# Second attention layer: reordered row evacuation, logits and maxima around the first half's weights, transposes for broadcasts, and PE clock-keeping matmuls

A Trainium2 kernel in raw Bass, reviewed for correctness before it was run.

## The reference

~~~python
import numpy as np
import jax
import jax.numpy as jnp
def _softmax(x, axis=-1):
    return jax.nn.softmax(x, axis=axis)
def _gelu(x):
    return jax.nn.gelu(x, approximate=True)
def _silu(x):
    return jax.nn.silu(x)
def _sigmoid(x):
    return jax.nn.sigmoid(x)
def _layernorm(x, axis=-1, eps=1e-05):
    m = jnp.mean(x, axis=axis, keepdims=True)
    v = jnp.var(x, axis=axis, keepdims=True)
    return (x - m) / jnp.sqrt(v + eps)
def _scatter_add(tgt, idx, src, axis=0):
    return tgt.at[idx].add(src)
def _segment_sum(src, seg, n):
    return jax.ops.segment_sum(src, seg, n)
kernel_name = 'mk_gnn_resnorm_d2_gnn_r8_a479c0'
def setup_inputs(seed: int=0):
    np.random.seed(seed)
    _w = jnp.asarray
    def _rec_inputs():
        import jax
        import jax.numpy as jnp
        _gk = jax.random.key(seed)
        x = -0.0001538 + 1 * jax.random.normal(jax.random.fold_in(_gk, 1), (1024, 768), jnp.float32)
        src = jax.random.randint(jax.random.fold_in(_gk, 2), (16384,), 0, 1024, jnp.int32)
        dst = jax.random.randint(jax.random.fold_in(_gk, 3), (16384,), 0, 1024, jnp.int32)
        _o = jnp.argsort(dst, stable=True)
        src = src[_o]
        dst = dst[_o]
        return (x, src, dst)
    x, src, dst = _rec_inputs()
    def _L0_gnn_setup():
        import jax, jax.numpy as jnp
        import numpy as np
        NEG_SLOPE = 0.2
        EPS = 1e-16
        N_NODES = 1024
        N_EDGES = 8192
        D_IN = 768
        D_HID = 768
        H1 = 8
        H2 = 1
        def gat_layer(x, W, a_s, a_d, b, edge_index, concat):
            n = x.shape[0]
            H, C = a_s.shape
            h = (x @ W).reshape(n, H, C)
            src, dst = (edge_index[0], edge_index[1])
            alpha_s = jnp.einsum('nhc,hc->nh', h, a_s)
            alpha_d = jnp.einsum('nhc,hc->nh', h, a_d)
            e = jax.nn.leaky_relu(alpha_s[src] + alpha_d[dst], NEG_SLOPE)
            m = jax.ops.segment_max(e, dst, num_segments=n)
            e = jnp.exp(e - m[dst])
            denom = jax.ops.segment_sum(e, dst, num_segments=n)
            alpha = e / (denom[dst] + EPS)
            msg = h[src] * alpha[:, :, None]
            out = jax.ops.segment_sum(msg, dst, num_segments=n)
            out = out.reshape(n, H * C) if concat else out.mean(axis=1)
            return out + b
        key = jax.random.key(seed)
        ks = jax.random.split(key, 10)
        x = jax.random.normal(ks[0], (N_NODES, D_IN), dtype=jnp.float32)
        edge_list = jax.random.randint(ks[1], (2, N_EDGES), 0, N_NODES, dtype=jnp.int32)
        s = 0.05
        W1 = jax.random.normal(ks[2], (D_IN, H1 * D_HID), dtype=jnp.float32) * s
        a_src1 = jax.random.normal(ks[3], (H1, D_HID), dtype=jnp.float32) * s
        a_dst1 = jax.random.normal(ks[4], (H1, D_HID), dtype=jnp.float32) * s
        b1 = jnp.zeros((H1 * D_HID,), dtype=jnp.float32)
        W2 = jax.random.normal(ks[5], (H1 * D_HID, H2 * D_HID), dtype=jnp.float32) * s
        a_src2 = jax.random.normal(ks[6], (H2, D_HID), dtype=jnp.float32) * s
        a_dst2 = jax.random.normal(ks[7], (H2, D_HID), dtype=jnp.float32) * s
        b2 = jnp.zeros((H2 * D_HID,), dtype=jnp.float32)
        return {'x': x, 'W1': W1, 'a_src1': a_src1, 'a_dst1': a_dst1, 'b1': b1, 'W2': W2, 'a_src2': a_src2, 'a_dst2': a_dst2, 'b2': b2, 'edge_list': edge_list}
    _L0_gnn_all = _L0_gnn_setup()
    _L0_gnn_in = {k: v for k, v in _L0_gnn_all.items() if k in ('W1', 'a_src1', 'a_dst1', 'b1', 'W2', 'a_src2', 'a_dst2', 'b2')}
    del _L0_gnn_all
    def _L1_gnn_setup():
        import jax, jax.numpy as jnp
        import numpy as np
        N_NODES = 1250
        D = 768
        N_EDGES = 20000
        def gcn_conv(x, W, b, src, dst, n_nodes):
            h = x @ W
            deg = jax.ops.segment_sum(jnp.ones_like(dst, dtype=h.dtype), dst, num_segments=n_nodes)
            dinv = jnp.where(deg > 0, jax.lax.rsqrt(deg), 0.0)
            norm = dinv[src] * dinv[dst]
            msgs = h[src] * norm[:, None]
            out = jax.ops.segment_sum(msgs, dst, num_segments=n_nodes)
            return out + b
        def add_self_loops(edge_index, n_nodes):
            loop = jnp.arange(n_nodes, dtype=edge_index.dtype)
            src = jnp.concatenate([edge_index[0], loop])
            dst = jnp.concatenate([edge_index[1], loop])
            return (src, dst)
        key = jax.random.key(seed)
        k1, k2, k3, k4 = jax.random.split(key, 4)
        x = jax.random.normal(k1, (N_NODES, D), dtype=jnp.float32)
        edge_index = jax.random.randint(k2, (2, N_EDGES), 0, N_NODES, dtype=jnp.int32)
        glorot = float(np.sqrt(6.0 / (D + D)))
        W1 = jax.random.uniform(k3, (D, D), jnp.float32, -glorot, glorot)
        W2 = jax.random.uniform(k4, (D, D), jnp.float32, -glorot, glorot)
        b1 = jnp.zeros((D,), jnp.float32)
        b2 = jnp.zeros((D,), jnp.float32)
        return {'x': x, 'W1': W1, 'b1': b1, 'W2': W2, 'b2': b2, 'edge_index': edge_index}
    _L1_gnn_all = _L1_gnn_setup()
    _L1_gnn_in = {k: v for k, v in _L1_gnn_all.items() if k in ('W1', 'b1', 'W2', 'b2')}
    del _L1_gnn_all
    return {'x': x, 'src': src, 'dst': dst, 'L0_gnn_W1': _L0_gnn_in['W1'], 'L0_gnn_a_src1': _L0_gnn_in['a_src1'], 'L0_gnn_a_dst1': _L0_gnn_in['a_dst1'], 'L0_gnn_b1': _L0_gnn_in['b1'], 'L0_gnn_W2': _L0_gnn_in['W2'], 'L0_gnn_a_src2': _L0_gnn_in['a_src2'], 'L0_gnn_a_dst2': _L0_gnn_in['a_dst2'], 'L0_gnn_b2': _L0_gnn_in['b2'], 'L1_gnn_W1': _L1_gnn_in['W1'], 'L1_gnn_b1': _L1_gnn_in['b1'], 'L1_gnn_W2': _L1_gnn_in['W2'], 'L1_gnn_b2': _L1_gnn_in['b2']}
def reference(x, src, dst, L0_gnn_W1, L0_gnn_a_src1, L0_gnn_a_dst1, L0_gnn_b1, L0_gnn_W2, L0_gnn_a_src2, L0_gnn_a_dst2, L0_gnn_b2, L1_gnn_W1, L1_gnn_b1, L1_gnn_W2, L1_gnn_b2):
    import jax
    import jax.numpy as jnp
    def _L0_gnn_ref(x, W1, a_src1, a_dst1, b1, W2, a_src2, a_dst2, b2, edge_list):
        import jax, jax.numpy as jnp
        import numpy as np
        NEG_SLOPE = 0.2
        EPS = 1e-16
        N_NODES = 1024
        N_EDGES = 8192
        D_IN = 768
        D_HID = 768
        H1 = 8
        H2 = 1
        def gat_layer(x, W, a_s, a_d, b, edge_index, concat):
            n = x.shape[0]
            H, C = a_s.shape
            h = (x @ W).reshape(n, H, C)
            src, dst = (edge_index[0], edge_index[1])
            alpha_s = jnp.einsum('nhc,hc->nh', h, a_s)
            alpha_d = jnp.einsum('nhc,hc->nh', h, a_d)
            e = jax.nn.leaky_relu(alpha_s[src] + alpha_d[dst], NEG_SLOPE)
            m = jax.ops.segment_max(e, dst, num_segments=n)
            e = jnp.exp(e - m[dst])
            denom = jax.ops.segment_sum(e, dst, num_segments=n)
            alpha = e / (denom[dst] + EPS)
            msg = h[src] * alpha[:, :, None]
            out = jax.ops.segment_sum(msg, dst, num_segments=n)
            out = out.reshape(n, H * C) if concat else out.mean(axis=1)
            return out + b
        h = gat_layer(x, W1, a_src1, a_dst1, b1, edge_list, concat=True)
        h = jax.nn.elu(h)
        out = gat_layer(h, W2, a_src2, a_dst2, b2, edge_list, concat=True)
        return out
    def _L1_gnn_ref(x, W1, b1, W2, b2, edge_index):
        import jax, jax.numpy as jnp
        import numpy as np
        N_NODES = 1250
        D = 768
        N_EDGES = 20000
        def gcn_conv(x, W, b, src, dst, n_nodes):
            h = x @ W
            deg = jax.ops.segment_sum(jnp.ones_like(dst, dtype=h.dtype), dst, num_segments=n_nodes)
            dinv = jnp.where(deg > 0, jax.lax.rsqrt(deg), 0.0)
            norm = dinv[src] * dinv[dst]
            msgs = h[src] * norm[:, None]
            out = jax.ops.segment_sum(msgs, dst, num_segments=n_nodes)
            return out + b
        def add_self_loops(edge_index, n_nodes):
            loop = jnp.arange(n_nodes, dtype=edge_index.dtype)
            src = jnp.concatenate([edge_index[0], loop])
            dst = jnp.concatenate([edge_index[1], loop])
            return (src, dst)
        n = x.shape[0]
        src, dst = add_self_loops(edge_index, n)
        h = gcn_conv(x, W1, b1, src, dst, n)
        h = jax.nn.relu(h)
        out = gcn_conv(h, W2, b2, src, dst, n)
        return out
    edge_index = jnp.stack([src, dst])
    x = _layernorm(x + _L0_gnn_ref(x, L0_gnn_W1, L0_gnn_a_src1, L0_gnn_a_dst1, L0_gnn_b1, L0_gnn_W2, L0_gnn_a_src2, L0_gnn_a_dst2, L0_gnn_b2, edge_index), axis=-1)
    x = _layernorm(x + _L1_gnn_ref(x, L1_gnn_W1, L1_gnn_b1, L1_gnn_W2, L1_gnn_b2, edge_index), axis=-1)
    return x
_drawn_inputs = setup_inputs
def setup_inputs(seed=0):
    import zlib
    import numpy as np
    out = dict(_drawn_inputs(seed))
    spreads = {'L0_gnn_b1': (0.0, 0.1),
     'L0_gnn_b2': (0.0, 0.1),
     'L1_gnn_b1': (0.0, 0.1),
     'L1_gnn_b2': (0.0, 0.1)}
    factors = {}
    for name, (base, spread) in spreads.items():
        noise = np.random.default_rng([zlib.crc32(name.encode()), seed]).standard_normal(out[name].shape)
        drawn = base * np.exp(spread * noise) if base else spread * noise
        out[name] = jnp.asarray(drawn.astype(out[name].dtype))
    for name, factor in factors.items():
        out[name] = (out[name] * factor).astype(out[name].dtype)
    return out
~~~

## The kernel before

This version passed the check below.

Parts that the change does not touch are left out, as marked.

~~~python
import concourse.bass as bass
from concourse import mybir
from contextlib import ExitStack
F32 = mybir.dt.float32
F32R = mybir.dt.float32r
BF16 = mybir.dt.bfloat16
F16 = mybir.dt.float16
I16 = mybir.dt.int16
I32 = mybir.dt.int32
ALU = mybir.AluOpType
ACT = mybir.ActivationFunctionType
AX = mybir.AxisListType
P = 128
N = 1024
NB = N // P
D = 768
FB = D // P
HC = D // 2
H = 8
E = 16384
ET = E // P
HALF = N // 2
HNB = HALF // P
LN_EPS = 1e-5
DEN_EPS = 1e-16
SLOPE = 0.2
EXACT_COUNT = 4096.0
NOT_LINKED = -1e30
LOWEST = -3.0e38
RAW, PARTS = 3, 4
SBUF_FROM = 16512
SBUF_TO = 229344
def split_products(nc, out, stationary, moving, first, last, grouped=True):
    (sh, sl), (mh, ml) = stationary, moving
    nc.tensor.matmul(out, sh, mh, start=first, stop=False, skip_group_check=not grouped)
    nc.tensor.matmul(out, sh, ml, start=False, stop=False, skip_group_check=not grouped)
    return nc.tensor.matmul(out, sl, mh, start=False, stop=last, skip_group_check=not grouped)
def gnn_resnorm(nc, x, src, dst, gat_w1, gat_a_src1, gat_a_dst1, gat_b1, gat_w2, gat_a_src2, gat_a_dst2, gat_b2,
                gcn_w1, gcn_b1, gcn_w2, gcn_b2, out):
    ctx = ExitStack()
    def sem(name):
        return nc.alloc_semaphore(name=name)
    with ctx:
# ... lines 44 to 64 left out
        FREE = place[0]
        psum = ctx.enter_context(nc.psum_tensor("psum", [P, 8 * 512], F32))
        banks = [psum[:, 512 * i:512 * (i + 1)] for i in range(8)]
        logits_d = nc.dram_tensor("logits_scratch", [H * NB, P], F32, kind="Internal").ap()
        expo_d = nc.dram_tensor("expo_scratch", [2 * HNB, P], F32, kind="Internal").ap()
        dinv_d = nc.dram_tensor("dinv_scratch", [NB, P], F32, kind="Internal").ap()
        mask_d = nc.dram_tensor("mask_scratch", [P, NB * N], BF16, kind="Internal").ap()
        h_d = nc.dram_tensor("h_scratch", [H * FB, P, NB, 2, P], F32, kind="Internal").ap()
        logits2_d = nc.dram_tensor("logits2_scratch", [HNB, P], F32, kind="Internal").ap()
        expo2_d = nc.dram_tensor("expo2_scratch", [2 * HNB, P], F32, kind="Internal").ap()
        h2_d = nc.dram_tensor("h2_scratch", [N, D], F32, kind="Internal").ap()
        x1_d = nc.dram_tensor("x1_scratch", [N, D], F32, kind="Internal").ap()
# ... lines 77 to 88 left out
CW = 512
QN = H * D // CW
WD = 64
NW = N // WD
TG = 8
FIRM = 8
SLOTS = FIRM + 2
EP = ET // 2
U = 2 * H
def graph_and_layers(nc, sem, put, psum, banks, t):
# ... lines 99 to 169 left out
    psum_rows = put("psum_rows", 135168, [P, HALF], F32)
    rden = put("rden", 137216, [P, HALF], F32)
    w2r = put("w2r", 139264, [P, 3, D], F32)
    rows = [put("rows0", 148480, [P, 2, D], F32), put("rows1", 120832, [P, 2, D], F32)]
    he = put("he", 155648, [P, 2, HALF], F32)
    hr = put("hr", 159744, [P, 2, HALF], F32)
    top_junk = put("top_junk", 163840, [P, N], BF16)
    hc = [put(f"hc{i}", 165888 + 8192 * i, [P, NB, 2, P], F32R) for i in range(3)]
    DX = D + 2
    p2h = [put("p2h0", 0, [P, NB, HALF], F32R), put("p2h1", 102400, [P, NB, HALF], F32R)]
    p2l = [put("p2l0", 16384, [P, NB, HALF], F32R), put("p2l1", 118784, [P, NB, HALF], F32R)]
    e1b = put("e1b", 32768, [P, 2, HALF], F32)
    e2b = put("e2b", 36864, [P, 2, HALF], F32)
    pfb = put("pfb", 40960, [P, 2, HALF], F32)
    expo_row = put("expo_row", 45056, [P, 2, HALF], F32)
    gh = [put("gh0", 49152, [P, HNB, DX], F32R), put("gh1", 163904, [P, HNB, DX], F32R)]
    gl = [put("gl0", 61472, [P, HNB, DX], F32R), put("gl1", 176224, [P, HNB, DX], F32R)]
    h2r = put("h2r", 73792, [P, HNB, D], F32)
    h2_late = put("h2_late", 73792, [P, 2, D], F32)
    logit_row = [put("logit_row0", 86080, [P, HALF], F32), put("logit_row1", 88128, [P, HALF], F32)]
    a2_bc = put("a2_bc", 90176, [P, 2, D], F32)
    junk2 = [put("junk2_0", 96320, [P, D], BF16), put("junk2_1", 97856, [P, D], BF16)]
    logit2 = put("logit2", 99392, [P, 2, NB], F32)
    logit2_02 = put("logit2_02", 99456, [P, NB], F32)
    top_early = put("top_early", 99488, [P, NB], F32)
    top2 = put("top2", 99520, [P, NB], F32)
    expo2 = put("expo2", 99552, [P, 2, 2, HNB], F32)
    rden2 = put("rden2", 99616, [P, NB], F32)
    stats = put("stats1", 99648, [P, NB, 2, 6], F32)
    moments = put("moments1", 100032, [P, NB, 2], F32)
    root = put("root1", 100096, [P, NB], F32)
    shift = put("shift1", 100128, [P, NB], F32)
    mask2 = put("mask2", 120832, [P, NB, N], BF16)
    edges_in, rows_ready, const_g, const_v, const_c = (sem(n) for n in ("edges_in", "rows_ready", "const_g", "const_v", "const_c"))
    x_in = [sem(f"x_in{i}") for i in range(2)]
    key_int, key_made, keyT_full, low_out, key_out = (sem(n) for n in ("key_int", "key_made", "keyT_full", "low_out", "key_out"))
    span_done, touch_full, range_done = sem("span_done"), sem("touch_full"), sem("range_done")
# ... lines 207 to 232 left out
    a2_in, mask2_in, one_done = sem("a2_in"), sem("mask2_in"), sem("one_done")
    h2_in = [sem(f"h2_in{i}") for i in range(2)]
    g_hi, g_lo, late_out, logit2_sum = (sem(n) for n in ("g_hi", "g_lo", "late_out", "logit2_sum"))
    row_full, row_out, top2_sum = sem("row_full"), sem("row_out"), sem("top2_sum")
    expo2_step, expo2_full = sem("expo2_step"), sem("expo2_full")
    xb = [sem(f"xb{i}") for i in range(2)]
    agg_full, bank_free, agg_step, norm_step, norm_root = (sem(n) for n in ("agg_full", "bank_free", "agg_step", "norm_step", "norm_root"))
    x1_normed, sx_hi, sx_lo, c_hi, c_loops = (sem(n) for n in ("x1_normed", "sx_hi", "sx_lo", "c_hi", "c_loops"))
    x1_out = [sem(f"x1_out{i}") for i in range(2)]
    conv_sync, conv_gpsimd, conv_scalar, conv_vector, conv_tensor = graph_convolution(
        nc, put, banks, t, list(hot_ready + hot_free), agg_full, x1_normed, x1_out, sx_hi, sx_lo, bank_free, c_hi, c_loops)
    LATER = U * NB
    def block_rows(c):
        at = 3 * CW * (c // 2) + D * (c % 2)
        return psum[:, at:at + D]
    def pieces(c):
        return ((0, CW), (CW, D)) if c % 2 == 0 else ((0, D - CW), (D - CW, D))
    LOGITS2 = [(b, 0) for b in range(HNB)] + [(b, 1) for b in range(HNB)] + [(b, 0) for b in range(HNB, NB)] + [(b, 1) for b in range(HNB, NB)]
    def logits2_by(b, k):
        return LOGITS2.index((b, k)) + 1
    STEPS = QN * NB
    XG = 2 * FB
    XA = 4
    BLOCK_AT = {(b // 2, 1 + 4 * (b % 2)): b for b in range(NB)}
    MASK_AT = {(b // 2, 3 + 4 * (b % 2)): b for b in range(NB)}
    LOGITS_AT = {3 * m + 4: m for m in range(3)}
    def segments(q):
        if q % 3 == 0:
            return [(2 * (q // 3), 0, 0, CW)]
        if q % 3 == 1:
            return [(2 * (q // 3), 1, 0, CW // 2), (2 * (q // 3) + 1, 0, CW // 2, CW)]
        return [(2 * (q // 3) + 1, 1, 0, CW)]
    parts_before = [0]
    for q in range(QN):
        for b in range(NB):
            parts_before.append(parts_before[-1] + 2 * len(segments(q)))
    def mask_of(b):
# ... lines 270 to 278 left out
    with nc.Block() as block:
        @block.sync
        def _(sp):
# ... lines 282 to 292 left out
            def save_exponents(v):
                sp.wait_ge(expo_step, 4 * v + 4)
                if v >= 1:
                    sp.wait_ge(expo_in, 16 * v)
                sp.dma_start(expo_d.rearrange("k p -> p k"), expo[:, :, :].rearrange("p k c -> p (k c)"), allow_slow_non_contiguous=True).then_inc(expo_saved, 16)
            def spread_exponents(v):
                sp.wait_ge(expo_saved, 16 * (v + 1))
# ... lines 300 to 377 left out
            for u in range(U):
# ... lines 379 to 388 left out
                for k in range(FB):
# ... lines 390 to 410 left out
                    if u == U - 1 and k == 3:
                        sp.wait_ge(logit2_sum, logits2_by(HNB - 1, 0))
                        sp.dma_start(logits2_d.rearrange("b p -> p b"), logit2[:, 0, 0:HNB], allow_slow_non_contiguous=True).then_inc(logits_out, 16)
                        sp.wait_ge(logits_out, 80)
                        sp.dma_start(logit_row[0][:, :], logits2_d.rearrange("b p -> (b p)").partition_broadcast(P)).then_inc(row_in, 16)
# ... lines 416 to 433 left out
            sp.wait_ge(expo2_step, 12)
            sp.dma_start(expo2_d.rearrange("k p -> p k"), expo2[:, 1, :, :].rearrange("p k c -> p (k c)"), allow_slow_non_contiguous=True).then_inc(expo_saved, 16)
            sp.wait_ge(expo_saved, 16 * (U + 1))
            sp.wait_ge(ex_done, U * FB)
            sp.dma_start(expo_row[:, :, :].rearrange("p k n -> p (k n)"), expo2_d.rearrange("k p -> (k p)").partition_broadcast(P)).then_inc(expo_in, 16)
            load_x(1)
            sp.wait_ge(logit2_sum, 4 * HNB)
            sp.wait_ge(top2_sum, 2 * NB)
            sp.wait_ge(dinv_out, 16)
            conv_sync(sp)
        @block.gpsimd
        def _(pool):
            nc.gpsimd.iota(lane_i[:, :], pattern=[[1, NB * WD]], base=0, channel_multiplier=0).then_inc(const_g, 1)
            nc.gpsimd.iota(pair_i[:, :], pattern=[[1, EP], [0, 2]], base=0, channel_multiplier=0).then_inc(const_g, 1)
            nc.gpsimd.iota(win_i[:, :], pattern=[[WD, NW]], base=0, channel_multiplier=0).then_inc(const_g, 1)
            nc.gpsimd.memset(ident[:, :], 0.0).then_inc(const_g, 1)
            pool.wait_ge(const_g, 4)
            nc.gpsimd.affine_select(out=ident[:, :], in_=ident[:, :], compare_op=ALU.not_equal, fill=1.0, base=0,
# ... lines 452 to 476 left out
        def _(act):
# ... lines 478 to 498 left out
            for w in range(NW):
                act.wait_ge(count_full, w + 1)
                nc.scalar.copy(countT[:, :, w * WD:(w + 1) * WD], count_bank(w)[:, :].rearrange("p (s d) -> p s d", s=NB)).then_inc(count_out, 1)
                if w < XA:
                    x_high(2 * XA + w)
# ... lines 504 to 507 left out
            def main_high(n):
                act.wait_ge(main_full, n + 1)
                if n >= 4:
                    act.wait_ge(h_saved[n % 4], 16 * (n // 4))
                nc.scalar.copy(st[n % 4][:, :, 0, :], banks[n % 6][:, :].rearrange("p (g c) -> p g c", g=4)).then_inc(main_hi, 1)
            def exponentials(v, i):
                if i == 0:
# ... lines 515 to 520 left out
            def weight_high(v, i):
# ... lines 522 to 524 left out
                elif i == 0 and v >= 2:
                    act.wait_ge(a_full, (v - 1) * FB)
                nc.scalar.copy(ph[v % 2][:, i, :], pf[:, i % 2, :]).then_inc(p_hi, 1)
            for q in range(QN):
                for b in range(NB):
# ... lines 530 to 556 left out
                    if (q, b) == (5, 2):
                        act.wait_ge(dinvT_full, 1)
                        nc.scalar.copy(dinvT[:, :], banks[7][0:NB, 0:P]).then_inc(dinvT_done, 1)
            weight_high(0, NB - 1)
            def second_high(g):
# ... lines 562 to 564 left out
                elif g >= 3:
                    act.wait_ge(c_used, g - 2)
                nc.scalar.copy(w2h[:, g % 3, :], w2r[:, g % 3, :]).then_inc(w2_hi, 1)
            def bend(g):
                act.wait_ge(a_out, g + 1)
# ... lines 570 to 579 left out
            def leave(i):
                for c in range(2):
                    nc.scalar.copy(rows[i][:, c, :], block_rows(2 * i + c)).then_inc(rows_out, 1)
            def sum_high(v):
                act.wait_ge(p_sum, v * 7 + 7)
                if v == 0:
                    act.wait_ge(main_full, STEPS)
                if v == H + 1:
                    act.wait_ge(rows_saved[1], 16)
                nc.scalar.copy(psum_h[:, :], psum_rows[:, :]).then_inc(sum_hi, 1)
            def early_high(b):
                act.wait_ge(h2_in[b // 2], 16)
                nc.scalar.copy(gh[0][:, b, 0:D], h2r[:, b, :]).then_inc(g_hi, 1)
            sum_high(0)
            for u in range(U):
# ... lines 595 to 664 left out
            def late_high(c):
                nc.scalar.copy(gh[1][:, c, 0:D], block_rows(c)).then_inc(g_hi, 1)
            def exponentials2(half, i):
                c = LATER + half * NB + i
# ... lines 669 to 672 left out
                        act.wait_ge(expo2_full, k + 1)
                    frm = banks[7 - k][:, :] if half == 0 else expo_row[:, k, :]
                    last = nc.scalar.activation(e[:, i % 2, :], frm, ACT.Exp, bias=bias)
                last.then_inc(e_done, 1)
            act.wait_ge(a_full, U * FB)
            act.wait_ge(pair_full, 2)
            act.wait_ge(logit2_sum, logits2_by(HNB + 1, 0))
            for c in (0, 1):
                late_high(c)
            act.wait_ge(c_used, U * FB)
            act.wait_ge(logit2_sum, logits2_by(NB - 1, 0))
            for c in (2, 3):
                late_high(c)
            act.wait_ge(g_lo, HNB)
            for c in (2, 3):
                nc.scalar.copy(h2_late[:, c - 2, :], block_rows(c)).then_inc(late_out, 1)
            act.wait_ge(top2_sum, NB + HNB)
            nc.scalar.copy(logit_row[1][:, :], banks[6][:, :]).then_inc(row_out, 1)
            act.wait_ge(expo2_step, 7)
            for half in range(2):
                for i in range(NB + 1):
                    if i < NB:
                        if half == 1 and i == 0:
                            act.wait_ge(expo_in, 16 * (U + 1))
                        exponentials2(half, i)
                    if half == 1 and i == NB:
                        act.wait_ge(agg_full, HNB)
                        for j in range(NB):
                            counts_high(nc, ch, countT, 0, j).then_inc(c_hi, 1)
                    if i >= 1:
                        act.wait_ge(p_full, LATER + half * NB + i)
                        if half == 1 and i == 1:
                            act.wait_ge(top2_sum, 2 * NB)
                        nc.scalar.copy(p2h[half][:, i - 1, :], pfb[:, (i - 1) % 2, :]).then_inc(p_hi, 1)
            for b in range(NB):
                act.wait_ge(norm_step, NORM_STEPS * b + NORM_ROOT)
                nc.scalar.activation(root[:, b:b + 1], root[:, b:b + 1], ACT.Sqrt).then_inc(norm_root, 1)
# ... lines 710 to 715 left out
        def _(dve):
# ... lines 717 to 730 left out
            dve.wait_ge(const_g, 5)
            nc.vector.tensor_scalar(neg_ident[:, :], ident[:, :], -1.0, None, ALU.mult).then_inc(const_c, 1)
            dve.wait_ge(edges_in, 32)
            nc.vector.tensor_scalar(parts_i[:, 1, 1, :], edge_i[:, 0, :], P - 1, None, ALU.bitwise_and).then_inc(key_int, 1)
# ... lines 735 to 771 left out
            for j in range(ET // TG):
                nc.vector.tensor_tensor(hot_low[:, 0:P * ET].rearrange("p (l t) -> p l t", t=ET)[:, :, j * TG:(j + 1) * TG], lanes[:, :, :],
                                        key16[:, j * TG:(j + 1) * TG].unsqueeze(1).to_broadcast([P, P, TG]), ALU.is_equal).then_inc(low_hot, 1)
            dve.wait_ge(range_done, 9)
            dve.wait_ge(low_out, 1)
# ... lines 777 to 811 left out
            def logits_of(m):
# ... lines 813 to 818 left out
                nc.vector.tensor_scalar(src_logit02[:, hs, :], src_logit[:, hs, :], SLOPE, None, ALU.mult).then_inc(logit_sum, 1)
            def logits_turned(m, bank):
                dve.wait_ge(logitT_full, m + 1)
                if m >= 1:
                    dve.wait_ge(logits_out, 16 * m)
                nc.vector.tensor_copy(logitT[:, :], bank[0:2 * NB, 0:P]).then_inc(logitT_done, 1)
            def exponents(v, to):
                half, h = v // H, v % H
# ... lines 827 to 875 left out
            def second_low(g):
                dve.wait_ge(w2_hi, g + 1)
                nc.vector.tensor_tensor(w2l[:, g % 3, :], w2r[:, g % 3, :], w2h[:, g % 3, :].bitcast(F32), ALU.subtract).then_inc(w2_lo, 1)
            def inverse(v, bank):
                dve.wait_ge(den_full, v + 1)
                if v >= 1:
                    dve.wait_ge(a_out, v * FB)
                nc.vector.reciprocal(rden[:, :], bank[:, :]).then_inc(rden_done, 1)
            for q in range(QN):
                for b in range(NB):
# ... lines 886 to 931 left out
                    dve.wait_ge(ex_done, g - 1)
                nc.vector.tensor_tensor(mean[:, g % 2, :], banks[6 + g % 2][:, :], rden[:, :], ALU.mult).then_inc(a_out, 1)
            def head_sum(g):
                dve.wait_ge(ex_done, g + 1)
                nc.vector.scalar_tensor_tensor(out=he[:, g % 2, :], in0=he[:, g % 2, :], scalar=1.0, in1=hr[:, g % 2, :],
                                               op0=ALU.min, op1=ALU.add).then_inc(h_sum, 1)
            def head_low(g):
                dve.wait_ge(h_hi, g + 1)
                nc.vector.scalar_tensor_tensor(out=hl[:, g % 3, :], in0=he[:, g % 2, :], scalar=1.0, in1=hh[:, g % 3, :].bitcast(F32),
                                               op0=ALU.subtract, op1=ALU.subtract).then_inc(h_lo, 1)
            def logit_of(b, k):
                n = logits2_by(b, k) - 1
                if n >= 2:
                    dve.wait_ge(logit2_sum, n - 1)
                if b < HNB:
                    dve.wait_ge(a2_in, 32)
                    dve.wait_ge(h2_in[b // 2], 16)
                    row = h2r[:, b, :]
                elif k and b >= NB - 2:
                    dve.wait_ge(late_out, b - NB + 3)
                    row = h2_late[:, b - NB + 2, :]
                else:
                    row = block_rows(b - HNB)
                nc.vector.tensor_tensor_reduce(out=junk2[n % 2][:, :], in0=row, in1=a2_bc[:, k, :], scale=1.0, scalar=0.0,
                                               op0=ALU.mult, op1=ALU.add, accum_out=logit2[:, k, b:b + 1]).then_inc(logit2_sum, 1)
            def ones_beside():
                zeros = ident[:, 0:2 * HNB].rearrange("p (b c) -> p b c", c=2)
                nc.vector.tensor_scalar(gh[0][:, :, D:DX], zeros, 0.0, 1.0, ALU.mult, ALU.add).then_inc(one_done, 1)
                nc.vector.tensor_scalar(gl[0][:, :, D:DX], zeros, 0.0, None, ALU.mult).then_inc(one_done, 1)
            def late_ones_beside():
                zeros = ident[:, 0:2 * HNB].rearrange("p (b c) -> p b c", c=2)
                dve.wait_ge(a_full, U * FB)
                nc.vector.tensor_scalar(gh[1][:, :, D:DX], zeros, 0.0, 1.0, ALU.mult, ALU.add).then_inc(one_done, 1)
                nc.vector.tensor_scalar(gl[1][:, :, D:DX], zeros, 0.0, None, ALU.mult).then_inc(one_done, 1)
            def row_low(b):
                dve.wait_ge(g_hi, b + 1)
                if b < HNB:
                    row = h2r[:, b, :]
                elif b < NB - 2:
                    row = block_rows(b - HNB)
                else:
                    dve.wait_ge(late_out, b - NB + 3)
                    row = h2_late[:, b - NB + 2, :]
                nc.vector.tensor_tensor(gl[b // HNB][:, b % HNB, 0:D], row, gh[b // HNB][:, b % HNB, 0:D].bitcast(F32), ALU.subtract).then_inc(g_lo, 1)
            def top_of_early(b):
                if b == 0:
                    dve.wait_ge(row_in, 16 * (U + 1))
                    dve.wait_ge(mask2_in, 16)
                    dve.wait_ge(logit2_sum, 2 * HNB)
                if b >= 2:
                    dve.wait_ge(top2_sum, b - 1)
                nc.vector.tensor_tensor_reduce(out=junk2[b % 2][:, 0:HALF], in0=logit_row[0][:, :], in1=mask2[:, b, 0:HALF], scale=1.0, scalar=LOWEST,
                                               op0=ALU.subtract, op1=ALU.max, accum_out=top_early[:, b:b + 1]).then_inc(top2_sum, 1)
            def top_of_all(b):
                if b == 0:
                    dve.wait_ge(row_full, 1)
                    dve.wait_ge(logit2_sum, logits2_by(HNB, 1))
                    row = banks[6][:, :]
                elif b < HNB:
                    row = banks[6][:, :]
                else:
# ... lines 993 to 997 left out
            def exponents2(half):
                bs, s = slice(half * HNB, (half + 1) * HNB), (1, 7)[half]
                dve.wait_ge(top2_sum, NB + HNB * (half + 1))
                if half:
                    dve.wait_ge(logit2_sum, 4 * HNB)
                ad = logit2[:, 1, bs]
                nc.vector.tensor_tensor(top2[:, bs], top2[:, bs], top_early[:, bs], ALU.max).then_inc(expo2_step, 1)
# ... lines 1005 to 1011 left out
            def smaller_logits(half):
                bs = slice(half * HNB, (half + 1) * HNB)
                dve.wait_ge(logit2_sum, logits2_by((half + 1) * HNB - 1, 0))
                nc.vector.tensor_scalar(logit2_02[:, bs], logit2[:, 0, bs], SLOPE, None, ALU.mult).then_inc(expo2_step, 1)
            for u in range(U):
# ... lines 1017 to 1167 left out
                nc.vector.scalar_tensor_tensor(out=sxl[:, b, :], in0=x1[:, b, :], scalar=dinv[:, b:b + 1], in1=sxh[:, b, :].bitcast(F32),
                                               op0=ALU.mult, op1=ALU.subtract).then_inc(sx_lo, 1)
            for b in range(HNB, NB):
                top_of_early(b)
            late_ones_beside()
            dve.wait_ge(pair_full, 2)
            dve.wait_ge(top2_sum, NB)
            logit_of(HNB, 0)
            logit_of(HNB + 1, 0)
            dve.wait_ge(c_used, U * FB)
            logit_of(HNB + 2, 0)
            logit_of(HNB + 3, 0)
            dve.wait_ge(g_hi, NB - 2)
            logit_of(HNB, 1)
            for b in range(HNB):
                top_of_all(b)
            exponents2(0)
            smaller_logits(1)
            logit_of(HNB + 1, 1)
            row_low(HNB)
            row_low(HNB + 1)
            for half in range(2):
                for i in range(NB + 1):
                    if i < NB:
                        weights2(half, i)
                    if i >= 1:
                        weight_low2(half, i - 1)
                    if (half, i) == (0, 1):
                        dve.wait_ge(logit2_sum, logits2_by(HNB + 1, 1))
                        for b in range(HNB, NB):
                            top_of_all(b)
                    if (half, i) == (0, 2):
                        dve.wait_ge(top2_sum, 2 * NB)
                        logit_of(NB - 2, 1)
                        logit_of(NB - 1, 1)
                    if (half, i) == (0, 3):
                        exponents2(1)
                    if (half, i) in ((0, 4), (0, 5)):
                        row_low(NB - 6 + i)
                    if (half, i) == (1, 0):
                        for b in range(HNB - 1):
                            bank_out(b)
                    if (half, i) == (1, 2):
                        bank_out(HNB - 1)
            dve.wait_ge(c_hi, HNB)
            for c in range(HNB):
                loops_high(nc, ch, countT, ident, 0, c).then_inc(c_loops, 1)
            for b in range(NB):
                if b >= HNB:
                    bank_out(b)
                measure(b)
                if b >= 1:
                    scaled_low(b - 1)
                scale_of(b)
            scaled_low(NB - 1)
            conv_vector(dve)
        @block.tensor
        def _(pe):
            pe.wait_ge(const_g, 5)
            for i in (1, 0):
                pe.wait_ge(key_made, 2 - i)
                nc.tensor.transpose(banks[6 - i][:, 0:P], key_f[:, i, :], ident[:, :]).then_inc(keyT_full, 1)
            pe.wait_ge(span_done, 5)
            nc.tensor.transpose(banks[7][0:NW, 0:P], touch[:, 0, :], ident[:, :]).then_inc(touch_full, 1)
            pe.wait_ge(rows_ready, 64)
            K = H * FB
# ... lines 1234 to 1247 left out
            def lessen_x(g):
                f, half = g % FB, g // FB
                pe.wait_ge(x_hi, g + 1)
                nc.tensor.matmul(x_bank(g)[:, :], neg_ident[:, :], xTh[:, f, half * HALF:(half + 1) * HALF],
                                 start=False, stop=True, skip_group_check=True).then_inc(x_less, 1)
            pe.wait_ge(low_out, 1)
            pe.wait_ge(key_out, 1)
# ... lines 1255 to 1265 left out
            for w in range(NW):
# ... lines 1267 to 1269 left out
                if w == 0:
                    nc.tensor.matmul(bank[:, 0:P], zero_b[:, 0:P], zero_b[:, 0:P], start=True, stop=True, skip_group_check=True).then_inc(hot_free[0], SLOTS)
                for j in range(FIRM):
                    pe.wait_ge(hot_ready[w], j + 1)
# ... lines 1274 to 1281 left out
                with pe.Fori(FIRM // 2, pairs) as q:
                    for j in range(2):
                        pe.wait_ge(hot_ready[w], q * 2 + (j + 1))
                        nc.tensor.matmul(bank[:, :], hot_low[:, bass.ds(q * 2 + first + j, P, ET)], hot_key[w % 2][:, FIRM + j, :],
                                         start=False, stop=False, skip_group_check=True).then_inc(hot_free[w], 1)
                first, pairs = next_first, next_pairs
                nc.tensor.matmul(bank[:, 0:P], zero_b[:, 0:P], zero_b[:, 0:P], start=False, stop=True, skip_group_check=True).then_inc(count_full, 1)
                if w < XA:
                    turn_x(2 * XA + w)
# ... lines 1291 to 1295 left out
            for q in range(QN):
                if q >= 1:
                    pe.wait_ge(w_lo, FB * q)
                for b in range(NB):
# ... lines 1300 to 1323 left out
                    if q in LOGITS_AT and b == 1:
# ... lines 1325 to 1328 left out
                        if m == 1:
                            pe.wait_ge(many_done, 1)
                        nc.tensor.transpose(banks[6][0:2 * NB, 0:P], src_logit[:, 2 * m:2 * m + 2, :].rearrange("p h b -> p (h b)"), ident[:, :]).then_inc(logitT_full, 1)
                    if (q, b) == (5, 1):
                        pe.wait_ge(dinv_done, 1)
                        pe.wait_ge(logitT_done, 1)
                        nc.tensor.transpose(banks[7][0:NB, 0:P], dinv[:, :], ident[:, :]).then_inc(dinvT_full, 1)
                        nc.tensor.matmul(banks[6][0:1, 0:1], many[:, NB:NB + 1], ones[:, 0:1], start=True, stop=True).then_inc(many_full, 1)
            def gather(u, k):
                g = u * FB + k
# ... lines 1339 to 1354 left out
            def project(u, k):
# ... lines 1356 to 1368 left out
                last.then_inc(c_used, 1)
            def sum_weights(v, bank):
                pe.wait_ge(sum_lo, v + 1)
                nc.tensor.matmul(bank[:, :], ones_r[:, :], psum_h[:, :], start=True, stop=False)
                nc.tensor.matmul(bank[:, :], ones_r[:, :], psum_l[:, :], start=False, stop=True).then_inc(den_full, 1)
            for u in range(U):
                v = u + 1
                gather(u, 0)
                if u == 0:
                    pe.wait_ge(main_lo, STEPS)
                    sum_weights(0, banks[0])
                    pe.wait_ge(logit_sum, 12)
                    nc.tensor.transpose(banks[1][0:2 * NB, 0:P], src_logit[:, H - 2:H, :].rearrange("p h b -> p (h b)"), ident[:, :]).then_inc(logitT_full, 1)
                gather(u, 1)
                gather(u, 2)
# ... lines 1384 to 1386 left out
                        pe.wait_ge(logitT_done, 4)
                    gather(u, 4)
                    project(u, 0)
                    project(u, 1)
                else:
                    project(u, 0)
                    gather(u, 3)
                    project(u, 1)
                    gather(u, 4)
                project(u, 2)
                gather(u, 5)
                project(u, 3)
                if v < U:
                    pe.wait_ge(a_out, u * FB + FB - 1)
                    sum_weights(v, banks[6])
                project(u, 4)
                project(u, 5)
            def spread(bank, c, column):
                return nc.tensor.matmul(bank[:, c * P:(c + 1) * P], column.to_broadcast([P, P]), ident[:, :], start=True, stop=True, skip_group_check=True)
            def add_source(half, s, c):
                bs = slice(c * P, (c + 1) * P)
                for i in range(2):
                    cs = slice(i * HC, (i + 1) * HC + 2 * i)
                    last = split_products(nc, banks[2 * c + i][:, 0:HC + 2 * i], (p2h[half][:, s, bs], p2l[half][:, s, bs]),
                                          (gh[s // HNB][:, s % HNB, cs], gl[s // HNB][:, s % HNB, cs]), s == 0, s == NB - 1)
                return last
            pe.wait_ge(a_out, U * FB)
            for c in range(HNB):
                pe.wait_ge(logit2_sum, logits2_by(HNB + c, 0))
                last = spread(banks[6], c, logit2[:, 0, HNB + c:HNB + c + 1])
            last.then_inc(row_full, 1)
            many_linked = pe.value_load(many_i[0:1, 0:1], min_val=0, max_val=N * NB)
            for k in range(2):
                pe.wait_ge(expo2_step, 5 + k)
                if k:
                    pe.wait_ge(row_out, 1)
                for c in range(HNB):
                    last = spread(banks[7 - k], c, expo2[:, 0, k, c:c + 1])
                last.then_inc(expo2_full, 1)
            pe.wait_ge(one_done, 4)
            pe.wait_ge(g_hi, NB)
            pe.wait_ge(late_out, 2)
            pe.wait_ge(logit2_sum, logits2_by(HNB + 1, 1))
            pe.wait_ge(g_lo, NB - 2)
            for s in range(NB):
                pe.wait_ge(p_lo, LATER + s + 1)
                if s >= NB - 2:
                    pe.wait_ge(g_lo, s + 1)
                for c in range(HNB - 1):
                    last = add_source(0, s, c)
                    if s == NB - 1:
                        last.then_inc(agg_full, 1)
            pe.wait_ge(e_done, LATER + NB)
            for s in range(NB):
                last = add_source(0, s, HNB - 1)
            last.then_inc(agg_full, 1)
            for group in ((0, 1), (2,), (3,)):
                for s in range(NB):
                    pe.wait_ge(p_lo, LATER + NB + s + 1)
                    for c in group:
                        if s == 0:
                            pe.wait_ge(bank_free, 2 * (c + 1))
                        last = add_source(1, s, c)
                        if s == NB - 1:
                            last.then_inc(agg_full, 1)
            conv_tensor(pe, many_linked)
NORM_STEPS, NORM_ROOT = 6, 4
def normalise(nc, dve, row, stats, moments, root, n, added, step, root_done):
    dve.wait_ge(added, 2 * n + 2)
    for i in range(2):
        nc.vector.bn_stats(stats[:, i, :], row[:, i * HC:(i + 1) * HC]).then_inc(step, 1)
    dve.wait_ge(step, NORM_STEPS * n + 2)
    nc.vector.bn_aggr(moments, stats.rearrange("p i s -> p (i s)")).then_inc(step, 1)
# ... lines 1460 to 1463 left out
    dve.wait_ge(step, NORM_STEPS * n + 5)
    nc.vector.tensor_scalar(row, row, moments[:, 0:1], root, ALU.subtract, ALU.mult).then_inc(step, 1)
def counts_high(nc, high, countT, half, i):
    return nc.scalar.copy(high[:, i, :], countT[:, i, half * HALF:(half + 1) * HALF])
def loops_high(nc, high, countT, ident, half, c):
    i = half * HNB + c
    return nc.vector.tensor_tensor(high[:, i, c * P:(c + 1) * P], countT[:, i, i * P:(i + 1) * P], ident[:, :], ALU.add)
def counts_low(nc, dve, low, high, countT, ident, half, number, step, done):
    for i in range(NB):
        c = i - half * HNB
# ... lines 1474 to 1476 left out
        if loops:
            tile = slice(c * P, (c + 1) * P)
            dve.wait_ge(step, number * HNB + c + 1)
            nc.vector.tensor_tensor(low[:, i, tile], low[:, i, tile].bitcast(F32), ident[:, :], ALU.add).then_inc(done, 1)
def graph_convolution(nc, put, banks, t, spare, x1_agg, x1_normed, x1_out, sx_hi, sx_lo, bank_free, ch_hi, ch_loops):
    countT, ident, dinv, gcn_bias1 = t["countT"], t["ident"], t["dinv"], t["gcn_bias1"]
# ... lines 1483 to 1511 left out
    CH = 2 * FB
# ... lines 1513 to 1571 left out
    def scalar(act):
        def chunk_high(g):
# ... lines 1574 to 1577 left out
            if g >= PARTS:
                act.wait_ge(w_used, g - PARTS + 1)
            nc.scalar.copy(wh[:, g % PARTS, :], wr[:, g % RAW, :]).then_inc(w_hi, 1)
        for half in range(2):
            for f in range(FB):
                if f < PARTS:
                    chunk_high(half * CH + f)
                act.wait_ge(y_out, half * FB + f + 1)
                nc.scalar.copy(yh[:, f, :], yf[:, f % 2, :]).then_inc(y_hi, 1)
            for k in range(FB):
                n = half * FB + k
# ... lines 1589 to 1601 left out
            if half == 1:
                act.wait_ge(row_done[0], HNB)
                act.wait_ge(row_done[1], HNB)
                for b in range(HNB):
                    nc.scalar.copy(xh[:, b, :], rows[:, b, :]).then_inc(rows_hi, 1)
            for c in range(HNB):
                row_full(act, half, c)
# ... lines 1609 to 1793 left out
_INS = ["x", "src", "dst", "L0_gnn_W1", "L0_gnn_a_src1", "L0_gnn_a_dst1", "L0_gnn_b1", "L0_gnn_W2", "L0_gnn_a_src2", "L0_gnn_a_dst2",
        "L0_gnn_b2", "L1_gnn_W1", "L1_gnn_b1", "L1_gnn_W2", "L1_gnn_b2"]
def kernel(**inputs):
# ... lines 1797 to 1802 left out
    for name in _INS:
        a = _np.ascontiguousarray(inputs[name])
        arrays[f"in_{name}"] = a
        args.append(nc.dram_tensor(f"in_{name}", a.shape, _mybir.dt.from_np(a.dtype), kind="ExternalInput").ap())
    out = nc.dram_tensor("out_0", (N, D), _mybir.dt.float32, kind="ExternalOutput").ap()
# ... lines 1808 to 1811 left out
~~~

## The change

The change shortens the wait before the second attention layer's aggregation. A third late block of `h2` is copied out of PSUM by ScalarE, so its destination logit and low part can be computed from SBUF while VectorE already produces weights. The remaining maxima, logits and low parts are spread over the first half's weight trips, and TensorE starts once block `HNB` is finished. Broadcast columns are made by PE transposes instead of fp32 matmuls, and dummy matmuls into idle banks keep the PE clock up.

~~~diff
--- before.py
+++ after.py
@@ -184,9 +184,9 @@
     expo_row = put("expo_row", 45056, [P, 2, HALF], F32)
     gh = [put("gh0", 49152, [P, HNB, DX], F32R), put("gh1", 163904, [P, HNB, DX], F32R)]
     gl = [put("gl0", 61472, [P, HNB, DX], F32R), put("gl1", 176224, [P, HNB, DX], F32R)]
     h2r = put("h2r", 73792, [P, HNB, D], F32)
-    h2_late = put("h2_late", 73792, [P, 2, D], F32)
+    h2_late = put("h2_late", 73792, [P, 3, D], F32)
     logit_row = [put("logit_row0", 86080, [P, HALF], F32), put("logit_row1", 88128, [P, HALF], F32)]
     a2_bc = put("a2_bc", 90176, [P, 2, D], F32)
     junk2 = [put("junk2_0", 96320, [P, D], BF16), put("junk2_1", 97856, [P, D], BF16)]
     logit2 = put("logit2", 99392, [P, 2, NB], F32)
@@ -247,8 +247,9 @@
         return psum[:, at:at + D]
     def pieces(c):
         return ((0, CW), (CW, D)) if c % 2 == 0 else ((0, D - CW), (D - CW, D))
     LOGITS2 = [(b, 0) for b in range(HNB)] + [(b, 1) for b in range(HNB)] + [(b, 0) for b in range(HNB, NB)] + [(b, 1) for b in range(HNB, NB)]
+    LATE = (NB - 2, NB - 1, HNB + 1)
     def logits2_by(b, k):
         return LOGITS2.index((b, k)) + 1
     STEPS = QN * NB
     XG = 2 * FB
@@ -687,8 +688,9 @@
             for c in (2, 3):
                 nc.scalar.copy(h2_late[:, c - 2, :], block_rows(c)).then_inc(late_out, 1)
             act.wait_ge(top2_sum, NB + HNB)
             nc.scalar.copy(logit_row[1][:, :], banks[6][:, :]).then_inc(row_out, 1)
+            nc.scalar.copy(h2_late[:, 2, :], block_rows(1)).then_inc(late_out, 1)
             act.wait_ge(expo2_step, 7)
             for half in range(2):
                 for i in range(NB + 1):
                     if i < NB:
@@ -946,11 +948,11 @@
                 if b < HNB:
                     dve.wait_ge(a2_in, 32)
                     dve.wait_ge(h2_in[b // 2], 16)
                     row = h2r[:, b, :]
-                elif k and b >= NB - 2:
-                    dve.wait_ge(late_out, b - NB + 3)
-                    row = h2_late[:, b - NB + 2, :]
+                elif k and b > HNB:
+                    dve.wait_ge(late_out, LATE.index(b) + 1)
+                    row = h2_late[:, LATE.index(b), :]
                 else:
                     row = block_rows(b - HNB)
                 nc.vector.tensor_tensor_reduce(out=junk2[n % 2][:, :], in0=row, in1=a2_bc[:, k, :], scale=1.0, scalar=0.0,
                                                op0=ALU.mult, op1=ALU.add, accum_out=logit2[:, k, b:b + 1]).then_inc(logit2_sum, 1)
@@ -966,13 +968,13 @@
             def row_low(b):
                 dve.wait_ge(g_hi, b + 1)
                 if b < HNB:
                     row = h2r[:, b, :]
-                elif b < NB - 2:
+                elif b == HNB:
                     row = block_rows(b - HNB)
                 else:
-                    dve.wait_ge(late_out, b - NB + 3)
-                    row = h2_late[:, b - NB + 2, :]
+                    dve.wait_ge(late_out, LATE.index(b) + 1)
+                    row = h2_late[:, LATE.index(b), :]
                 nc.vector.tensor_tensor(gl[b // HNB][:, b % HNB, 0:D], row, gh[b // HNB][:, b % HNB, 0:D].bitcast(F32), ALU.subtract).then_inc(g_lo, 1)
             def top_of_early(b):
                 if b == 0:
                     dve.wait_ge(row_in, 16 * (U + 1))
@@ -1182,29 +1184,30 @@
             for b in range(HNB):
                 top_of_all(b)
             exponents2(0)
             smaller_logits(1)
-            logit_of(HNB + 1, 1)
             row_low(HNB)
-            row_low(HNB + 1)
             for half in range(2):
                 for i in range(NB + 1):
                     if i < NB:
                         weights2(half, i)
                     if i >= 1:
                         weight_low2(half, i - 1)
-                    if (half, i) == (0, 1):
-                        dve.wait_ge(logit2_sum, logits2_by(HNB + 1, 1))
-                        for b in range(HNB, NB):
-                            top_of_all(b)
                     if (half, i) == (0, 2):
+                        top_of_all(HNB)
+                        top_of_all(HNB + 1)
+                    if (half, i) == (0, 3):
+                        top_of_all(HNB + 2)
+                        top_of_all(HNB + 3)
                         dve.wait_ge(top2_sum, 2 * NB)
+                    if (half, i) == (0, 4):
+                        logit_of(HNB + 1, 1)
+                    if (half, i) in ((0, 5), (0, 6), (0, 7)):
+                        row_low(i)
+                    if (half, i) == (0, NB):
                         logit_of(NB - 2, 1)
                         logit_of(NB - 1, 1)
-                    if (half, i) == (0, 3):
                         exponents2(1)
-                    if (half, i) in ((0, 4), (0, 5)):
-                        row_low(NB - 6 + i)
                     if (half, i) == (1, 0):
                         for b in range(HNB - 1):
                             bank_out(b)
                     if (half, i) == (1, 2):
@@ -1401,9 +1404,12 @@
                     sum_weights(v, banks[6])
                 project(u, 4)
                 project(u, 5)
             def spread(bank, c, column):
-                return nc.tensor.matmul(bank[:, c * P:(c + 1) * P], column.to_broadcast([P, P]), ident[:, :], start=True, stop=True, skip_group_check=True)
+                return nc.tensor.transpose(bank[:, c * P:(c + 1) * P], column.to_broadcast([P, P]), ident[:, :])
+            def keep_clock(bank, n):
+                for i in range(n):
+                    nc.tensor.matmul(bank[:, :], gh[0][:, 0, 0:P], gh[0][:, 0, 0:HALF], start=True, stop=True, skip_group_check=True)
             def add_source(half, s, c):
                 bs = slice(c * P, (c + 1) * P)
                 for i in range(2):
                     cs = slice(i * HC, (i + 1) * HC + 2 * i)
@@ -1415,8 +1421,9 @@
                 pe.wait_ge(logit2_sum, logits2_by(HNB + c, 0))
                 last = spread(banks[6], c, logit2[:, 0, HNB + c:HNB + c + 1])
             last.then_inc(row_full, 1)
             many_linked = pe.value_load(many_i[0:1, 0:1], min_val=0, max_val=N * NB)
+            keep_clock(banks[7], 12)
             for k in range(2):
                 pe.wait_ge(expo2_step, 5 + k)
                 if k:
                     pe.wait_ge(row_out, 1)
@@ -1425,13 +1432,15 @@
                 last.then_inc(expo2_full, 1)
             pe.wait_ge(one_done, 4)
             pe.wait_ge(g_hi, NB)
             pe.wait_ge(late_out, 2)
-            pe.wait_ge(logit2_sum, logits2_by(HNB + 1, 1))
-            pe.wait_ge(g_lo, NB - 2)
+            keep_clock(banks[5], 12)
+            pe.wait_ge(late_out, 3)
+            pe.wait_ge(logit2_sum, logits2_by(HNB, 1))
+            pe.wait_ge(g_lo, HNB + 1)
             for s in range(NB):
                 pe.wait_ge(p_lo, LATER + s + 1)
-                if s >= NB - 2:
+                if s > HNB:
                     pe.wait_ge(g_lo, s + 1)
                 for c in range(HNB - 1):
                     last = add_source(0, s, c)
                     if s == NB - 1:
~~~

## The check

The check is the build for the chip, then a run in the instruction-level simulator with its race detector on. The run must end, and the outputs must be finite and agree with the reference within bounds. The ways it can end:

A. it passes
B. a data race: two accesses to the same memory (SBUF, PSUM or DRAM) that nothing orders, a PSUM bank conflict among them
C. a semaphore race: a wait that different increments can meet, or an increment or clear that is not ordered with a wait and can change what the wait sees
D. deadlock or hang: instructions wait on each other for ever, whether the build finds the cycle, the simulator stops, or the run times out
E. NaN or inf turns up in an output or on the way
F. wrong values: finite, but they differ from the reference by more than the check allows
G. a read of memory that was never written or still holds another tile's data, or an access out of bounds
H. the build refuses the kernel: no space, an operand or instruction that the hardware rules do not allow, or a check of the builder such as low-precision accumulation
I. the chip stops the program with an error

## The review, before the run

**SBUF placement.** `h2_late` grows to 3·768·4 = 9216 bytes, so it spans 73792 to 83008, below `logit_row0` at 86080. It now overlays `h2r` rows 0 to 2. ScalarE writes it only after `act.wait_ge(g_lo, HNB)` and after 12 logits, so every reader of `h2r` is done. Safe.

**`late_out`.** ScalarE increments it for blocks 6, 7 and 5 in that order, and `LATE = (NB - 2, NB - 1, HNB + 1)` matches. Waits for 1, 2 and 3 each have one meaning. Safe.

**Logit order and `junk2`.** The calls remain (4,1), (5,1), (6,1), (7,1), as in `LOGITS2`. `top_of_all(4)` follows logit 13, which `top_of_all(0)` waited for. `logit_of(5,1)` follows `dve.wait_ge(top2_sum, 2 * NB)`. Safe.

**Progress.** `exponents2(1)` now runs at (0, 8), before `weights2(1, 0)`. That call needs `expo_in`, which needs `expo2_step` 12. First-half weights do not need it. PE needs `g_lo` 6, 7 and 8, which come from trips 5, 6 and 7. No cycle is visible.

**PE overwriting banks 0 to 5.** `late_out` 3, `logit2_sum` 13 and `g_lo` 5 cover the ScalarE copy, `logit_of(HNB, 1)` and `row_low(HNB)`. Safe.

**`keep_clock`.** Bank 7's readers are finished through `a_out`, and PE's own later spreads overwrite it. Bank 5's last readers are covered by `g_hi` 8, `late_out` 2 and the 12 logits. `gh[0]` block 0 was written before VectorE's early `row_low` calls, which precede the logits that PE waited for. Operands are finite F32R. Safe.

**`spread`.** Transposing a column broadcast to [P, P] gives out[m, n] = col[n], as the matmul did. Dtypes are all fp32. A small risk is the builder's view of a step-0 input, or four groups in one bank without `skip_group_check`.

**Bank 1: the least trusted place.** `block_rows(0)` is columns 0 to 767, which is bank 0 and the lower half of bank 1. `block_rows(1)` is columns 768 to 1535, which is the upper half of bank 1 and bank 2. The new ScalarE line `nc.scalar.copy(h2_late[:, 2, :], block_rows(1))` therefore reads bank 1.

Its only recent guard is `act.wait_ge(top2_sum, NB + HNB)`, which is `top_of_all(3)`. After that same point VectorE runs `exponents2(0)`, `smaller_logits(1)` and `row_low(HNB)`, and the last reads `block_rows(0)`, so bank 1 too. `row_low(HNB)` waits only for `g_hi` 5, passed long before. It does not wait for `late_out` 3, and ScalarE does not wait for `g_lo` 5. Nothing orders the two.

They should also overlap in time. ScalarE first copies 512 columns (about 0.6 µs), then 768 (about 0.8 µs). VectorE does about six tiny operations, then 768 columns (about 0.9 µs).

The Trainium skill's PSUM page says that two engines on one bank and quadrant collide, reads against reads and disjoint columns included.

The old code orders exactly such read pairs. `late_high(0)` and `late_high(1)` wait for logit 10. `logit_of(HNB, 1)` waits for `g_hi` 6. The copy of bank 6 waits for the last `top_of_all` that reads it. None of these has a visible data hazard. The old code also had ScalarE out of banks 0 to 2 by the time VectorE did `row_low(HNB)`. The new copy breaks that separation.

The repair would be for ScalarE to wait for `g_lo` `HNB + 1` before the copy, or for `row_low(HNB)` to wait for `late_out` 3.

**Numerics.** Low parts are still row minus rounded row, from an fp32 copy. No change of value is expected.

Chances: A 0.21, B 0.67, C 0.01, D 0.03, E 0.01, F 0.02, G 0.01, H 0.03, I 0.01.

Forecast: B

## The result

The version failed with a data race.

~~~text
PsumBankConflict: PSUM bank conflict (core 0): DVE READ(psum) and the earlier Activation READ(psum) both use PSUM bank 1, partitions 0-31, and nothing orders them: the earlier instruction is Activation instruction #1046 and engine DVE is only synchronized with Activation instructions through #1040. Two engines may not access one 2048-byte PSUM bank within the same 32-partition quadrant at the same time, reads included and whether or not their bytes overlap (here partitions 0-127 on Activation and 0-127 on DVE): the bank is one single-ported RAM per partition and the hardware does not arbitrate. On trn2 the NEFF runs to completion and NRT reports TRAINIUM_NC_ERROR_TYPE_PSUM_COLLISION (NRT_EXEC_COMPLETED_WITH_ERR, code 1004), a colliding read can return corrupted data and a colliding Activation or DVE write is mostly dropped; measured for every pairing of a PE write, an Activation read or write and a DVE read or write in one block, clean across quadrants and across banks. Order the two with a semaphore wait, or put them on different banks. (neuron-cc's scheduler fences such pairs, in a pass concourse does not run; Tile serializes the accesses to each PSUM bank.)
Prior Instruction I-4034 : ACT TensorCopy out=[dt.float32@h2_late_162_set+1536:[[2304, 128], [1, 768]]] in=[dt.float32@psum_set+768:[[4096, 128], [1, 768]]]  update:S[late_out]++1
Current Instruction I-9518 : DVE TensorTensor wait:S[g_hi]>=5 out=[dt.float32r@gl1_160_set:[[3080, 128], [1, 768]]] in=[dt.float32@psum_set:[[4096, 128], [1, 768]], dt.float32@gh1_158_set:[[3080, 128], [1, 768]]] op=AluOpType.subtract  update:S[g_lo]++1
~~~

## The repair

A later version passed the same check. Against the failing version:

~~~diff
--- before.py
+++ after.py
@@ -683,26 +683,28 @@
             act.wait_ge(c_used, U * FB)
             act.wait_ge(logit2_sum, logits2_by(NB - 1, 0))
             for c in (2, 3):
                 late_high(c)
             act.wait_ge(g_lo, HNB)
             for c in (2, 3):
                 nc.scalar.copy(h2_late[:, c - 2, :], block_rows(c)).then_inc(late_out, 1)
             act.wait_ge(top2_sum, NB + HNB)
             nc.scalar.copy(logit_row[1][:, :], banks[6][:, :]).then_inc(row_out, 1)
-            nc.scalar.copy(h2_late[:, 2, :], block_rows(1)).then_inc(late_out, 1)
             act.wait_ge(expo2_step, 7)
             for half in range(2):
                 for i in range(NB + 1):
                     if i < NB:
                         if half == 1 and i == 0:
                             act.wait_ge(expo_in, 16 * (U + 1))
                         exponentials2(half, i)
+                    if (half, i) == (0, 0):
+                        act.wait_ge(g_lo, HNB + 1)
+                        nc.scalar.copy(h2_late[:, 2, :], block_rows(1)).then_inc(late_out, 1)
                     if half == 1 and i == NB:
                         act.wait_ge(agg_full, HNB)
                         for j in range(NB):
                             counts_high(nc, ch, countT, 0, j).then_inc(c_hi, 1)
                     if i >= 1:
                         act.wait_ge(p_full, LATER + half * NB + i)
                         if half == 1 and i == 1:
                             act.wait_ge(top2_sum, 2 * NB)
                         nc.scalar.copy(p2h[half][:, i - 1, :], pfb[:, (i - 1) % 2, :]).then_inc(p_hi, 1)
~~~

## Which parts matter

Each of these was run through the same check:

- only the part of the repair at lines 692 to 692 (from `nc.scalar.copy(h2_late[:, 2, :], block_rows(1)).then_inc(late_out, 1)`) of the failing version: deadlocked ("DeadlockException: Deadlock detected! / simulate(): machine quiescent with 13 timeline(s) still parked — deadlock: /   core 0 I-1392: parked on SemWait { wait: SyncWait { sync_type: semaphore, id: 237, ant_name: Some("expo2_step"), wait_mode: sem_ge_imm, wait_value: Some(12), wait_reg: None }, receive_overhead_ns: 0 }")
- only the part of the repair at lines 700 to 700 (from `if half == 1 and i == NB:`) of the failing version: failed with a data race, as before

## Why

**The fault.** The change adds one ScalarE line, `nc.scalar.copy(h2_late[:, 2, :], block_rows(1)).then_inc(late_out, 1)`. It also leaves `row_low(HNB)` on VectorE reading `block_rows(0)` straight from PSUM. The two blocks share a bank.

`block_rows(c)` starts at column `3 * CW * (c // 2) + D * (c % 2)`. Block 0 is columns 0 to 767, or bytes 0 to 3071: bank 0 and the lower half of bank 1. Block 1 is columns 768 to 1535, or bytes 3072 to 6143: the upper half of bank 1 and bank 2. The bytes are disjoint, but bank 1 is common.

The tool names this pair. The ScalarE copy reads `psum_set+768` into `h2_late` at offset 1536, which is the third slot (2·768). The VectorE subtract reads `psum_set` from column 0 into the start of `gl1`, which is block `HNB`.

**No order in either direction.**
- ScalarE reaches its copy after `act.wait_ge(top2_sum, NB + HNB)`, which `top_of_all(3)` satisfies. VectorE's `row_low(HNB)` comes later, after `exponents2(0)` and `smaller_logits(1)`, so this wait says nothing about it.
- `row_low(HNB)` waits for `g_hi` 5. Earlier, `dve.wait_ge(g_hi, NB - 2)` had already waited for 6, which is `late_high(1)`.
- Counting only copies, six more follow `late_high(1)`: two more `late_high`, two into `h2_late`, one into `logit_row[1]`, and the new one. That fits "synchronized with Activation instructions through #1040" against #1046.

In the version before, the last ScalarE read of bank 1 printed ahead of the two `row_low` calls was `late_high(1)`, which `g_hi` 6 covers.

**The repair.** `act.wait_ge(g_lo, HNB + 1)` removes the fault. The four early rows bring `g_lo` to 4 and `row_low(HNB)` makes it 5, so the copy starts after the subtract has finished. This is a true order between the two reads, so it cures the conflict and does not merely silence the check. `late_out` still reaches 3, and TensorE still waits for that and for `g_lo` 5 before overwriting banks 0 to 2.

The move behind `act.wait_ge(expo2_step, 7)` would not be enough by itself. Step 7 is `smaller_logits(1)`, which stands before `row_low(HNB)` in VectorE's order. Placing the copy after `exponentials2(0, 0)` starts the exponentials first. The same wait at the copy's old place, or `row_low(HNB)` waiting for `late_out` 3, looks sufficient too (both not run).

**The partial runs.** Adding the new block while keeping the old copy still races, since the old copy is still unordered.

Deleting the old copy alone deadlocks. On VectorE, `logit_of(HNB + 1, 1)` at trip (0, 4) waits for `late_out` 3, which now has only two increments. `exponents2(1)` stands behind it at (0, NB), and the printed wait for `expo2_step` 12 is `sp.wait_ge(expo2_step, 12)`. So the sync engine waits for VectorE, which waits for an increment that no longer exists. TensorE's `pe.wait_ge(late_out, 3)` cannot be met either. This is a missing increment, not a cycle. The other parked timelines are not identified.

**What has nothing to do with it.** The repair leaves the enlarged `h2_late`, the transposes in `spread`, `keep_clock` and the moved maxima and logits as they were, and the repaired version passes with them. The failing run does not show whether the two reads overlap in time on a chip.

## On a chip

It can do harm on a chip if the two reads overlap: the Trainium skill's PSUM page says that a ScalarE read and a VectorE read of one bank and quadrant raise `PSUM_COLLISION` (status 1004) even at disjoint columns, and that colliding readers mostly get wrong data. The tool message names the same error and says that a colliding read can return corrupted data; whether these two reads would meet in time is not shown.

## The review in hindsight

The review forecast B and named the exact pair, the shared bank and the wait that the repair later used. The deciding step was turning `block_rows(0)` and `block_rows(1)` into column ranges, seeing both in bank 1, and then checking each side's last wait: `top2_sum` 12 for ScalarE and `g_hi` 5 for VectorE. It also asked what had kept the two engines apart before the change.

One small excess: "They should also overlap in time" and its microsecond estimates were not needed. The tool reports that nothing orders the two, which the waits alone had already shown. The 0.21 left on A was generous once neither engine was found to wait for the other.

## What to carry to other kernels

When a copy out of PSUM is added or moved to another engine, convert every operand to bank numbers and list the other engine's reads of those banks as well as its writes. Blocks that straddle a bank boundary can make neighbours with disjoint bytes share a bank. For each such pair, name the wait or chain of waits that orders them, and check that the awaited increment does not come from an instruction ahead of the access on its engine. When moving a copy that increments a semaphore, move the increment with it, since later waits count on it.
